# A change to a kernel

A Trainium2 kernel in raw Bass. Each change is traced through the code before it is run; then its result is given, and at the end why.

## The inputs

From the reference program:

~~~python
kernel_name = 'mk_conv_attn_hybrid_d2_conv_nhwc256_76ab5a'
~~~

The reference program's inputs, by name, type and shape:

~~~text
x: float32 [2, 64, 64, 256]
L0_conv_W_lk: float32 [256, 256]
L0_conv_W_rk: float32 [256, 256]
L0_conv_W_lv: float32 [256, 256]
L0_conv_W_rv: float32 [256, 256]
L0_conv_W_out: float32 [256, 256]
L0_conv_ln_agg_g: float32 [256]
L0_conv_ln_agg_b: float32 [256]
L0_conv_W1: float32 [256, 512]
L0_conv_b1: float32 [512]
L0_conv_W2: float32 [512, 256]
L0_conv_b2: float32 [256]
L0_conv_ln2_g: float32 [256]
L0_conv_ln2_b: float32 [256]
L1_attn_Wq: float32 [256, 256]
L1_attn_bq: float32 [256]
L1_attn_Wk: float32 [256, 256]
L1_attn_bk: float32 [256]
L1_attn_Wv: float32 [256, 256]
L1_attn_bv: float32 [256]
L1_ffn_U_i: float32 [256, 256]
L1_ffn_V_i: float32 [256, 256]
L1_ffn_b_i: float32 [256]
L1_ffn_U_f: float32 [256, 256]
L1_ffn_V_f: float32 [256, 256]
L1_ffn_b_f: float32 [256]
L1_ffn_U_c: float32 [256, 256]
L1_ffn_V_c: float32 [256, 256]
L1_ffn_b_c: float32 [256]
L1_ffn_U_o: float32 [256, 256]
L1_ffn_V_o: float32 [256, 256]
L1_ffn_b_o: float32 [256]
~~~

## The kernel

This version passes the check below. Parts that the changes do not touch are left out, as marked.

~~~python
from contextlib import ExitStack
import numpy as np
import concourse.bass as bass
# ... lines 4 to 9 stand in the diff
P = 128
B, N, D = 2, 64, 256
H = 8
DK = D // H
G = 2
HG = H // G
T = N * N
KT = D // P
LN_EPS = 1e-5
class Phase:
    def __init__(self, nc, stack, name):
        self.nc, self.stack, self.name, self.sems = nc, stack, name, []
        stack.callback(self.clear)
    def clear(self):
        with self.nc.Block() as block:
            @block.sync
            def _(sp):
                for sem in self.sems:
                    sp.sem_clear(sem)
    def sb(self, name, shape, dtype=F32):
        return self.stack.enter_context(self.nc.sbuf_tensor(f"{self.name}_{name}", shape, dtype))
    def ps(self, name, shape):
        return self.stack.enter_context(self.nc.psum_tensor(f"{self.name}_{name}", shape, F32))
    def sem(self, name):
        self.sems.append(self.stack.enter_context(self.nc.semaphore(f"{self.name}_{name}")))
        return self.sems[-1]
HEAD = 32
def start_at_head(nc, sems):
    with nc.Block() as block:
        @block.sync
        def _(sp):
            for sem in sems:
                sp.sem_inc(sem, HEAD)
def k_rows(w):
    return w.rearrange("(k p) n -> p k n", p=P)
def scores_phase(nc, b, x, w_lk, w_rk, ident_d, att):
    with ExitStack() as stack:
        ph = Phase(nc, stack, f"sc{b}")
        ident = ph.sb("ident", [P, P])
        wlk = ph.sb("wlk", [P, KT, D])
        wrk = ph.sb("wrk", [P, KT, D])
        lkT = ph.sb("lkT", [P, G, T])
        rkT = ph.sb("rkT", [P, G, T])
        BLK = 512
        NBLK = T // BLK
        with ExitStack() as inner:
# ... lines 56 to 58 left out
            psT = pj.ps("psT", [P, KT, BLK])
            psP = pj.ps("psP", [P, 2 * G, BLK])
            w_in = pj.sem("w_in")
            x_in = [pj.sem(f"x_in{s}") for s in range(2)]
            turned = pj.sem("turned")
# ... lines 64 to 66 left out
            start_at_head(nc, [turned, xT_done, projected, stored])
            with nc.Block() as block:
                @block.sync
                def _(sp):
                    sp.dma_start(ident[:, :], ident_d).then_inc(w_in, 16)
                    sp.dma_start(wlk[:, :, :], k_rows(w_lk)).then_inc(w_in, 16)
                    sp.dma_start(wrk[:, :, :], k_rows(w_rk)).then_inc(w_in, 16)
                    xb = x[b].rearrange("x a d -> (x a) d")
                    with sp.Fori(0, NBLK // 2) as i:
                        for s in range(2):
                            n = i * 2 + s
                            sp.wait_ge(turned, HEAD + n - 1)
                            sp.dma_start(xin[:, s], xb[bass.ds(n * BLK, BLK), :].rearrange("(t p) d -> p t d", p=P)).then_inc(x_in[s], 16)
                @block.tensor
                def _(pe):
                    pe.wait_ge(w_in, 48)
                    with pe.Fori(0, NBLK // 2) as i:
                        for s in range(2):
# ... lines 85 to 87 left out
                            for k in range(KT):
                                for t in range(BLK // P):
                                    mm = pe.transpose(psT[:, k, t * P:(t + 1) * P], xin[:, s, t, k * P:(k + 1) * P], ident[:, :])
                            mm.then_inc(turned, 1)
                            pe.wait_ge(xT_done, HEAD + n + 1)
                            for j in range(2 * G):
                                w, g = (wlk, wrk)[j // G], j % G
                                pe.wait_ge(stored, HEAD + (n - 1) * (2 * G) + j + 1)
                                for k in range(KT):
                                    mm = pe.matmul(psP[:, j, :], w[:, k, g * P:(g + 1) * P], xT[:, s, k, :], start=(k == 0), stop=(k == KT - 1))
                                mm.then_inc(projected, 1)
                @block.scalar
                def _(act):
                    with act.Fori(0, NBLK // 2) as i:
                        for s in range(2):
                            n = i * 2 + s
                            act.wait_ge(turned, HEAD + n + 1)
                            act.wait_ge(projected, HEAD + (n - 1) * (2 * G))
                            nc.scalar.copy(xT[:, s], psT[:, :, :]).then_inc(xT_done, 1)
                @block.vector
                def _(dve):
                    with dve.Fori(0, NBLK // 2) as i:
                        for s in range(2):
                            n = i * 2 + s
                            for j in range(2 * G):
                                dst = (lkT, rkT)[j // G]
                                dve.wait_ge(projected, HEAD + n * (2 * G) + j + 1)
                                nc.vector.tensor_copy(dst[:, j % G, bass.ds(n * BLK, BLK)], psP[:, j, :]).then_inc(stored, 1)
        with ExitStack() as inner:
# ... lines 117 to 134 left out
            shifted = sm.sem("shifted")
# ... lines 136 to 145 left out
            with nc.Block() as block:
                @block.gpsimd
                def _(pool):
                    with pool.Fori(0, NA // 2) as i:
                        for s in range(2):
                            n = i * 2 + s
                            pool.wait_ge(scored, HEAD + n - 1)
                            for g in range(G):
                                nc.gpsimd.tensor_copy(lks[:, s, g], lk_v[:, g, bass.ds(n * AB, AB), :]).then_inc(lk_cut, 1)
                @block.tensor
                def _(pe):
                    with pe.Fori(0, NA // 2) as i:
                        for s in range(2):
# ... lines 159 to 162 left out
                            for a in range(AB):
                                for g in range(G):
                                    for h in range(HG):
                                        r = slice(h * DK, (h + 1) * DK)
                                        mm = pe.matmul(psS[g * N:(g + 1) * N, s, h, a * N:(a + 1) * N], lks[r, s, g, a, :], rks[r, s, g, a, :],
                                                       start=True, stop=True, tile_position=(h * DK, g * N))
                            mm.then_inc(scored, 1)
# ... lines 170 to 221 left out
def mix_phase(nc, b, x, w_lv, w_rv, ident_d, sel_d, mask_d, att, o_d):
    with ExitStack() as stack:
        ph = Phase(nc, stack, f"mx{b}")
        ident = ph.sb("ident", [P, P])
# ... lines 226 to 231 left out
        with ExitStack() as inner:
            rp = Phase(nc, inner, f"rp{b}")
            psT = rp.ps("psT", [P, 2, 512])
            psR = rp.ps("psR", [P, 2, 512])
            w_in = rp.sem("w_in")
            x_in = [rp.sem(f"x_in{s}") for s in range(2)]
            turned = rp.sem("turned")
# ... lines 239 to 256 left out
                    def turn(n, s, i):
                        pe.wait_ge(x_in[s], i * 32 + 32)
                        pe.wait_ge(xT_done, HEAD + n - 1)
                        for k in range(KT):
                            mm = pe.transpose(psT[:, s, k * P:(k + 1) * P], xin[:, s, k * P:(k + 1) * P], ident[:, :])
                        mm.then_inc(turned, 1)
# ... lines 263 to 293 left out
        with ExitStack() as inner:
            mp = Phase(nc, inner, f"mp{b}")
            YB = 8
            NYB = N // YB
            ZS = 4
# ... lines 299 to 303 left out
            Z = mp.sb("Z", [P, ZS, YB, D])
            cut = mp.sb("cut", [P, 2, 4, D])
            oS = mp.sb("oS", [P, 2, D])
            psT = mp.ps("psT", [P, 512])
# ... lines 308 to 313 left out
            zeroed = mp.sem("zeroed")
            psO_clear = mp.sem("psO_clear")
            turned = mp.sem("turned")
# ... lines 317 to 336 left out
                    def load(n, s):
                        sp.wait_ge(turned, HEAD + n - 1)
                        sp.dma_start(xin[:, s, :], x[b, bass.ds(n * 2, 2)].rearrange("x a d -> (x a) d")).then_inc(x_in[s], 16)
                        sp.wait_ge(gathered, HEAD + (n - 1) * NQ)
                        for c in range(2):
                            sp.dma_start(pair[c * N:(c + 1) * N, s, c], att[b, bass.ds(n * 2 + c, 1)].rearrange("o a (h y) -> (o a) h y", y=N)).then_inc(a_in[s], 16)
# ... lines 343 to 356 left out
                    def turn(n, s, r):
                        pe.wait_ge(x_in[s], r * 16 + 16)
                        pe.wait_ge(xT_done, HEAD + n)
                        for k in range(KT):
                            mm = pe.transpose(psT[:, k * P:(k + 1) * P], xin[:, s, k * P:(k + 1) * P], ident[:, :])
                        mm.then_inc(turned, 1)
# ... lines 363 to 388 left out
                    def step(n, s, r, first=False, last=False):
                        for c in range(NQ):
                            if c == 0:
                                pe.wait_ge(a_in[s], r * 32 + 32)
                            mix(n, s, c)
                            if c > 0:
                                gather(n, c - 1)
                            elif not first:
                                gather(n - 1, NQ - 1)
                            if c == 1 and not last:
                                turn(n + 1, 1 - s, r + s)
                            if c == 2 and not last:
                                lv(n + 1, 1 - s)
                        if last:
                            gather(n, NQ - 1)
# ... lines 404 to 436 left out
                    def step(n, s, r, first=False, last=False):
                        cut_heads(n, 0)
                        if not first:
                            keep_o(n - 1, 1 - s, r)
                        cut_heads(n, 1)
                        if not last:
                            keep_xT(n + 1, 1 - s)
                        cut_heads(n, 2)
                        if not last:
                            keep_lv(n + 1, 1 - s)
                        cut_heads(n, 3)
# ... lines 448 to 488 left out
        ph = Phase(nc, stack, "de")
        ident = ph.sb("ident", [P, P])
# ... lines 491 to 498 left out
        hT = ph.sb("hT", [P, 2, KT, P])
# ... lines 500 to 518 left out
        w_in = ph.sem("w_in")
# ... lines 520 to 569 left out
                def turn(dst, src, blocks, done):
                    for k in range(blocks):
                        mm = pe.transpose(dst[:, k * P:(k + 1) * P], src[:, k * P:(k + 1) * P], ident[:, :])
                    mm.then_inc(done, 1)
                def product(dst, lhsT, w, blocks, done):
                    for k in range(blocks):
                        mm = pe.matmul(dst, lhsT[:, k, :], w[:, k, :], start=(k == 0), stop=(k == blocks - 1))
                    mm.then_inc(done, 1)
# ... lines 578 to 701 left out
def attention_phase(nc, b, t_d, xlT_d, wqT, bq, wkT, bk, wvT, bv, ident_d, t2_d):
    NT = T // P
    BLK = 512
    NBLK = T // BLK
    KB = BLK // P
    with ExitStack() as stack:
        ph = Phase(nc, stack, f"at{b}")
        ident = ph.sb("ident", [P, P])
# ... lines 710 to 720 left out
            w_in = pj.sem("w_in")
# ... lines 722 to 778 left out
        with ExitStack() as inner:
# ... lines 780 to 782 left out
            S = ap.sb("S", [P, 2, NBLK, BLK])
# ... lines 784 to 790 left out
            tin = ap.sb("tin", [P, 2, D])
            t2 = ap.sb("t2", [P, 2, D])
            psS = ap.ps("psS", [P, 4, BLK])
            psT = ap.ps("psT", [P, 2, BLK])
# ... lines 795 to 802 left out
            shifted = ap.sem("shifted")
            exped = ap.sem("exped")
            turned = ap.sem("turned")
# ... lines 806 to 820 left out
            with nc.Block() as block:
                @block.sync
                def _(sp):
                    def load(n, s):
                        sp.wait_ge(added, HEAD + n - 1)
                        sp.dma_start(tin[:, s, :], t_d[b, bass.ds(n * P, P), :]).then_inc(t_in[s], 16)
                    def save(n, s):
                        sp.wait_ge(added, HEAD + n + 1)
                        sp.dma_start(t2_d[b, bass.ds(n * P, P), :], t2[:, s, :]).then_inc(t2_out[s], 16)
# ... lines 830 to 847 left out
                def _(pe):
# ... lines 849 to 855 left out
                    def turn(n, s, c):
                        pe.wait_ge(exped, HEAD + n * C + c + 1)
                        pe.wait_ge(pT_kept, HEAD + n * C + c - 1)
                        for t in range(KB):
                            mm = pe.transpose(psT[:, c % 2, t * P:(t + 1) * P], S[:, s, c, t * P:(t + 1) * P], ident[:, :])
                        mm.then_inc(turned, 1)
                    def weigh(n, s, c):
# ... lines 863 to 865 left out
                        for t in range(KB):
                            mm = pe.matmul(psO[:, s, 0:D], pT[:, c % 2, t, :], v[:, c * KB + t, :],
                                           start=(c == 0 and t == 0), stop=(c == C - 1 and t == KB - 1))
                        mm.then_inc(weighed, 1)
                    def body(n, s, r, ahead):
                        for step in range(C + 4):
                            if ahead and step < C:
                                score(n + 1, 1 - s, step)
                            if 3 <= step < C + 3:
                                turn(n, s, step - 3)
                            if 4 <= step:
                                weigh(n, s, step - 4)
# ... lines 878 to 881 left out
                def _(act):
# ... lines 883 to 890 left out
                    def body(n, s, r, ahead):
                        exponent(n, s, 0)
                        for c in range(C):
                            if c + 1 < C:
                                exponent(n, s, c + 1)
                            if ahead:
                                keep(n + 1, 1 - s, c)
# ... lines 898 to 901 left out
                def _(dve):
                    def most(n, s, c):
                        dve.wait_ge(kept, HEAD + n * C + c + 1)
                        nc.vector.tensor_reduce(mx[:, s, c:c + 1], S[:, s, c, :], AX_X, ALU.max).then_inc(maxed, 1)
                    def bias(n, s):
# ... lines 907 to 909 left out
                        nc.vector.tensor_scalar(shift[:, s, :], top[:, s, :], -SCALE, None, ALU.mult).then_inc(shifted, 1)
                    def keep_pT(n, s, c):
                        dve.wait_ge(turned, HEAD + n * C + c + 1)
                        dve.wait_ge(weighed, HEAD + n * C + c - 1)
                        nc.vector.tensor_copy(pT[:, c % 2], psT[:, c % 2, :].rearrange("p (t q) -> p t q", t=KB)).then_inc(pT_kept, 1)
                    def finish(n, s, r):
                        nc.vector.tensor_reduce(den[:, s, :], part[:, s, :], AX_X, ALU.add).then_inc(summed, 1)
# ... lines 917 to 920 left out
                        dve.wait_ge(t_in[s], r * 16 + 16)
                        dve.wait_ge(t2_out[s], HEAD + r * 16)
                        nc.vector.scalar_tensor_tensor(out=t2[:, s, :], in0=psO[:, s, 0:D], scalar=rden[:, s, :], in1=tin[:, s, :],
                                                       op0=ALU.mult, op1=ALU.add).then_inc(added, 1)
                    def body(n, s, r, ahead):
                        for step in range(C + 3):
                            if ahead and step < C:
                                most(n + 1, 1 - s, step)
                                if step == C - 1:
                                    bias(n + 1, 1 - s)
                            if step >= 3:
                                keep_pT(n, s, step - 3)
                        finish(n, s, r)
# ... lines 934 to 937 left out
def gates_phase(nc, t2_d, u, bg, ident_d, xg_d):
    NT = B * T // P
    GW = 3 * D
    with ExitStack() as stack:
        ph = Phase(nc, stack, "ga")
        ident = ph.sb("ident", [P, P])
# ... lines 944 to 946 left out
        tin = ph.sb("tin", [P, 2, D])
        xl = ph.sb("xl", [P, 2, D])
        xT = ph.sb("xT", [P, 2, KT, P])
        xg = ph.sb("xg", [P, 2, GW])
# ... lines 951 to 954 left out
        psT = ph.ps("psT", [P, 2, 512])
        psG = ph.ps("psG", [P, 2, 1024])
        w_in, eps_set, passed = ph.sem("w_in"), ph.sem("eps_set"), ph.sem("passed")
        t_in = [ph.sem(f"t_in{s}") for s in range(2)]
        g_out = [ph.sem(f"g_out{s}") for s in range(2)]
        stated, aggregated, rooted, inverted, normed, turned, xT_kept, made, biased = (
            ph.sem(n) for n in "stated aggregated rooted inverted normed turned xT_kept made biased".split())
        start_at_head(nc, [stated, aggregated, rooted, inverted, normed, turned, xT_kept, made, biased] + g_out)
        loads = [(ident[:, :], ident_d)] + [(w[:, :, j * D:(j + 1) * D], k_rows(u[j])) for j in range(3)] + [
            (bias[:, j * D:(j + 1) * D], bg[j].rearrange("(o n) -> o n", o=1).broadcast_to([P, D])) for j in range(3)]
        def iterations(eng, body):
            for i in range(4):
                body(i, i % 2, i // 2, lambda k, i=i: i - 2 * k >= 0)
            with eng.Fori(2, NT // 2) as r:
                for s in range(2):
                    body(r * 2 + s, s, r, lambda k: True)
            for i in range(NT, NT + 4):
                body(i, i % 2, i // 2, lambda k, i=i: i - 2 * k < NT)
        with nc.Block() as block:
            @block.sync
            def _(sp):
                for dst, src in loads:
                    sp.dma_start(dst, src).then_inc(w_in, 16)
                def body(i, s, r, live):
                    if live(0):
                        sp.wait_ge(normed, HEAD + i - 1)
                        sp.dma_start(tin[:, s, :], t2_d.rearrange("b t d -> (b t) d")[bass.ds(i * P, P), :]).then_inc(t_in[s], 16)
                    if live(2):
                        n = i - 4
                        sp.wait_ge(biased, HEAD + n + 1)
                        sp.dma_start(xg_d.rearrange("b t d -> (b t) d")[bass.ds(n * P, P), :], xg[:, s, :]).then_inc(g_out[s], 16)
                iterations(sp, body)
# ... lines 987 to 989 left out
            def _(pe):
                def body(i, s, r, live):
                    if live(1):
# ... lines 993 to 995 left out
                        for k in range(KT):
                            mm = pe.transpose(psT[:, s, k * P:(k + 1) * P], xl[:, s, k * P:(k + 1) * P], ident[:, :])
                        mm.then_inc(turned, 1)
                    if live(2):
# ... lines 1000 to 1002 left out
                        for lo, hi in ((0, 512), (512, GW)):
                            for k in range(KT):
                                mm = pe.matmul(psG[:, s, lo:hi], xT[:, s, k, :], w[:, k, lo:hi], start=(k == 0), stop=(k == KT - 1))
                        mm.then_inc(made, 1)
                pe.wait_ge(w_in, 16 * len(loads))
                iterations(pe, body)
            @block.scalar
            def _(act):
                def body(i, s, r, live):
                    if live(0):
                        act.wait_ge(aggregated, HEAD + i + 1)
                        nc.scalar.activation(std[:, s, :], mv[:, s, 1:2], ACT.Sqrt, bias=eps[:, :]).then_inc(rooted, 1)
                    if live(1):
                        n = i - 2
                        act.wait_ge(turned, HEAD + n + 1)
                        act.wait_ge(made, HEAD + n - 1)
                        nc.scalar.copy(xT[:, s], psT[:, s, 0:D].rearrange("p (k t) -> p k t", k=KT)).then_inc(xT_kept, 1)
                act.wait_ge(eps_set, 1)
                iterations(act, body)
            @block.vector
            def _(dve):
                def body(i, s, r, live):
                    if live(0):
                        dve.wait_ge(t_in[s], r * 16 + 16)
                        nc.vector.bn_stats(stats[:, s, :], tin[:, s]).then_inc(stated, 1)
                        dve.wait_ge(stated, HEAD + i + 1)
                        dve.sem_inc(passed, 1)
                        nc.vector.bn_aggr(mv[:, s, :], stats[:, s, :]).then_inc(aggregated, 1)
                    if live(2):
                        n = i - 4
                        dve.wait_ge(made, HEAD + n + 1)
                        dve.wait_ge(g_out[s], HEAD + (r - 2) * 16)
                        nc.vector.tensor_tensor(xg[:, s, :], psG[:, s, 0:GW], bias[:, :], ALU.add).then_inc(biased, 1)
                    if live(0):
                        dve.wait_ge(rooted, HEAD + i + 1)
                        nc.vector.reciprocal(rstd[:, s, :], std[:, s, :]).then_inc(inverted, 1)
                        dve.wait_ge(inverted, HEAD + i + 1)
                        dve.wait_ge(turned, HEAD + i - 1)
                        nc.vector.tensor_scalar(xl[:, s, :], tin[:, s, :], mv[:, s, 0:1], rstd[:, s, :], ALU.subtract, ALU.mult).then_inc(normed, 1)
                nc.vector.memset(eps[:, :], LN_EPS).then_inc(eps_set, 1)
# ... lines 1043 to 1281 stand in the diff
    mask = np.zeros((P, H), np.float32)
    for j in range(4):
        for xx in range(2):
            for h in range(H):
                p = 32 * j + 8 * xx + h
                mask[p, h] = 1.0
                for q in range(4):
                    sel[p, q, 8 * q + 2 * j + xx] = 1.0
    return {"ident": ident, "sel": sel, "mask": mask}
# ... lines 1291 to 1293 left out
def build(nc, aps, out, kind):
    att = nc.dram_tensor("att", (B, N, N, H * N), F32, kind=kind).ap()
    o_d = nc.dram_tensor("o", (B, N // 2, 2 * N, D), F32, kind=kind).ap()
    t_d = nc.dram_tensor("t", (B, T, D), F32, kind=kind).ap()
    xlT_d = nc.dram_tensor("xlT", (KT, P, B * T), F32, kind=kind).ap()
    t2_d = nc.dram_tensor("t2", (B, T, D), F32, kind=kind).ap()
    xg_d = nc.dram_tensor("xg", (B, T, 3 * D), F32, kind=kind).ap()
    x, ident = aps["x"], aps["ident"]
    w = {n: aps["L0_conv_" + n] for n in _L0}
    for b in range(B):
        scores_phase(nc, b, x, w["W_lk"], w["W_rk"], ident, att)
    for b in range(B):
        mix_phase(nc, b, x, w["W_lv"], w["W_rv"], ident, aps["sel"], aps["mask"], att, o_d)
    dense_phase(nc, x, o_d, w["W_out"], w["ln_agg_g"], w["ln_agg_b"], w["W1"], w["b1"], w["W2"], w["b2"], w["ln2_g"], w["ln2_b"], ident, t_d, xlT_d)
    for b in range(B):
        attention_phase(nc, b, t_d, xlT_d, aps["WqT"], aps["L1_attn_bq"], aps["WkT"], aps["L1_attn_bk"], aps["WvT"], aps["L1_attn_bv"], ident, t2_d)
    gates_phase(nc, t2_d, [aps["L1_ffn_U_" + g] for g in _GATES], [aps["L1_ffn_b_" + g] for g in _GATES], ident, xg_d)
    recurrent_phase(nc, xg_d, [aps["L1_ffn_V_" + g] for g in _GATES], ident, t2_d, out)
def kernel(**inputs):
# ... lines 1313 to 1316 left out
    given = {n: _np.ascontiguousarray(inputs[n]) for n in ["x"] + ["L0_conv_" + n for n in _L0] + ["L1_attn_" + n for n in _L1]
             + ["L1_ffn_" + m + "_" + g for m in ("U", "V", "b") for g in _GATES]}
    for n in ("q", "k", "v"):
        given[f"W{n}T"] = _np.ascontiguousarray(inputs[f"L1_attn_W{n}"].T)
    given.update(constants())
    nc = _bacc.Bacc("TRN2", target_bir_lowering=False, num_devices=1)
    arrays, aps = {}, {}
    for name, a in given.items():
# ... lines 1325 to 1330 stand in the diff
~~~

## The check

Each version is built for the chip and then run in the instruction-level simulator with its race detector on. The run must end, and the outputs must be finite and agree with the reference within bounds. A version can fail by a data race, a semaphore race, a deadlock, NaN or inf, wrong values, a read of memory that it has not written, or a refusal by the build. The simulator fills memory that was never written with NaN and refuses most reads of bytes that still belong to an earlier tile.

## Change 1, to the kernel above

~~~diff
--- before.py
+++ after.py
@@ -4,6 +4,7 @@
 from concourse import mybir
 F32 = mybir.dt.float32
 I32 = mybir.dt.int32
+F32R = mybir.dt.float32r
 ALU = mybir.AluOpType
 ACT = mybir.ActivationFunctionType
 AX_X = mybir.AxisListType.X
@@ -1043,239 +1044,245 @@
                 dve.wait_ge(w_in, 16 * len(loads))
                 iterations(dve, body)
 def recurrent_phase(nc, xg_d, v_d, ident_d, t2_d, out):
-    CHUNKS = P // B
-    L = T // CHUNKS
-    WARM = 48
+    L = T // P
     SAME = 2.0 ** -18
     GW = 3 * D
+    TURNS = (L + 1, L)
     with ExitStack() as stack:
         ph = Phase(nc, stack, "re")
         ident = ph.sb("ident", [P, P])
         w = ph.sb("w", [P, KT, GW])
-        hT = ph.sb("hT", [P, 2, KT, P])
-        h = ph.sb("h", [P, 2, D])
-        c = ph.sb("c", [P, 2, D])
-        hc = ph.sb("hc", [P, 2, D])
-        ig = ph.sb("ig", [P, 2, D])
-        tc = ph.sb("tc", [P, 2, D])
-        z = ph.sb("z", [P, 2, GW])
-        gate = ph.sb("gate", [P, 2, GW])
-        xg = ph.sb("xg", [P, 2, GW])
-        tin = ph.sb("tin", [P, 2, D])
-        os = ph.sb("os", [P, 2, D])
-        start = ph.sb("start", [P, 2, D])
-        shifted = ph.sb("shifted", [P, 2, D])
-        gap = ph.sb("gap", [P, 2 * D])
+        w_hi = ph.sb("w_hi", [P, KT, GW], F32R)
+        w_lo = ph.sb("w_lo", [P, KT, GW], F32R)
+        h_hi = ph.sb("h_hi", [P, B, KT, P], F32R)
+        h_lo = ph.sb("h_lo", [P, B, KT, P], F32R)
+        h = ph.sb("h", [P, B, D])
+        c = ph.sb("c", [P, B, D])
+        hc = ph.sb("hc", [P, B, D])
+        ig = ph.sb("ig", [P, B, D])
+        tc = ph.sb("tc", [P, B, D])
+        z = ph.sb("z", [P, B, GW])
+        gate = ph.sb("gate", [P, B, GW])
+        xg = ph.sb("xg", [P, B, 2, GW])
+        tin = ph.sb("tin", [P, B, 2, D])
+        os = ph.sb("os", [P, B, 2, D])
+        start = ph.sb("start", [P, 2, B, D])
+        moved = ph.sb("moved", [P, 2, B, D])
+        gap = ph.sb("gap", [P, 2 * B * D])
         most = ph.sb("most", [P, 1])
         most1 = ph.sb("most1", [1, 1])
         again = ph.sb("again", [1, 1], I32)
-        psA = ph.ps("psA", [P, 512])
-        psB = ph.ps("psB", [P, 512])
-        psT = ph.ps("psT", [P, 512])
+        number = ph.sb("number", [1, 1], I32)
+        psA = [ph.ps(f"psA{g}", [P, 512]) for g in range(B)]
+        psB = [ph.ps(f"psB{g}", [P, 512]) for g in range(B)]
+        psT = [ph.ps(f"psT{g}", [P, 512]) for g in range(B)]
         psM = ph.ps("psM", [P, 512])
         sem = ph.sem
         w_in = sem("w_in")
-        xg_in = [sem(f"xg_in{s}") for s in range(2)]
-        t_in = [sem(f"t_in{s}") for s in range(2)]
-        outed = [sem(f"outed{s}") for s in range(2)]
+        xg_in = [[sem(f"xg_in{g}{s}") for s in range(2)] for g in range(B)]
+        t_in = [[sem(f"t_in{g}{s}") for s in range(2)] for g in range(B)]
+        outed = [[sem(f"outed{g}{s}") for s in range(2)] for g in range(B)]
         ends_in = sem("ends_in")
-        q = {n: sem(n) for n in ("ig_made o_made turned hT_kept ig_added o_added i_ready g_ready o_ready ig_ready c_ready "
-                                 "tanh_ready h_ready hc_ready os_ready started cleared gapped gap_max gap_turned gap_most judged decided").split()}
+        per_group = ("ig_made o_made turned hi_ready hT_ready ig_added o_added i_ready g_ready o_ready ig_ready c_ready "
+                     "tanh_ready h_ready hc_ready os_ready").split()
+        q = [{n: sem(f"{n}{g}") for n in per_group} for g in range(B)]
+        w_hi_ready, w_lo_ready, zeroed, started, gapped, gap_max, gap_turned, gap_most, judged, decided = (
+            sem(n) for n in "w_hi_ready w_lo_ready zeroed started gapped gap_max gap_turned gap_most judged decided".split())
         seen = {e: sem(f"seen_{e}") for e in ("sp", "pe", "act", "dve", "pool")}
-        start_at_head(nc, list(q.values()) + list(seen.values()) + xg_in + t_in + outed + [ends_in])
-        x_rows = xg_d.rearrange("b (n s) d -> (b n) s d", s=L)
-        t_rows = t2_d.rearrange("b (n s) d -> (b n) s d", s=L)
-        out_rows = out.rearrange("b x y d -> (b x y) d").rearrange("(r s) d -> r s d", s=L)
-        def sweeps(eng, name, sweep):
-            with eng.Fori(0, CHUNKS) as k:
-                eng.wait_ge(q["decided"], HEAD + k + 1)
-                eng.sem_inc(seen[name], 1)
-                more = eng.value_load(again[0:1, 0:1], min_val=0, max_val=1)
-                with eng.If(more > 0):
-                    sweep(k)
-                if name == "dve":
-                    eng.sem_inc(q["decided"], 1)
+        start_at_head(nc, [v for d in q for v in d.values()] + [v for l in xg_in + t_in + outed for v in l]
+                      + [ends_in, zeroed, started, gapped, gap_max, gap_turned, gap_most, judged, decided])
+        rows = lambda a: a.rearrange("b (n s) d -> b n s d", s=L)
+        x_rows, t_rows, out_rows = rows(xg_d), rows(t2_d), rows(out.rearrange("b x y d -> b (x y) d"))
+        def at(v, step):
+            return v[:, bass.ds(step, 1), :].rearrange("n o d -> n (o d)")
+        def runs(eng, name, run):
+            run(0, False)
+            eng.wait_ge(decided, HEAD + 1)
+            with eng.While(lambda: eng.value_load(again[0:1, 0:1], min_val=0, max_val=1) > 0):
+                k = eng.value_load(number[0:1, 0:1], min_val=1, max_val=P + 1)
+                run(k, True)
+                if name != "dve":
+                    eng.wait_ge(decided, k + 1 + HEAD)
+                    eng.sem_inc(seen[name], 1)
+        def steps(eng, body, first=0):
+            with eng.Fori(first, L // 2) as r:
+                for s in range(2):
+                    body(r * 2 + s, s, r)
         with nc.Block() as block:
             @block.sync
             def _(sp):
-                def load(count, s, step, full, r):
-                    sp.wait_ge(q["o_added"], HEAD + count - 1)
-                    sp.dma_start(xg[:, s, :], x_rows[:, bass.ds(step, 1), :].rearrange("r o d -> r (o d)")).then_inc(xg_in[s], 16)
+                def load(k, g, n, s, full):
+                    sp.wait_ge(q[g]["o_added"], k * L + n - 1 + HEAD)
+                    sp.dma_start(xg[:, g, s, :], at(x_rows[g], n)).then_inc(xg_in[g][s], 16)
                     if full:
-                        sp.wait_ge(q["os_ready"], HEAD + count - WARM - 1)
-                        sp.dma_start(tin[:, s, :], t_rows[:, bass.ds(step, 1), :].rearrange("r o d -> r (o d)")).then_inc(t_in[s], 16)
-                def save(count, s, step):
-                    sp.wait_ge(q["os_ready"], HEAD + count - WARM + 1)
-                    sp.dma_start(out_rows[:, bass.ds(step, 1), :].rearrange("r o d -> r (o d)"), os[:, s, :]).then_inc(outed[s], 16)
-                def move_ends(steps):
-                    sp.wait_ge(q["h_ready"], HEAD + steps)
-                    sp.wait_ge(q["cleared"], HEAD + 1)
-                    last = 1
-                    for j, buf in enumerate((h, c)):
-                        for b in range(B):
-                            lo, hi = b * CHUNKS, (b + 1) * CHUNKS
-                            sp.dma_start(shifted[lo + 1:hi, j, :], buf[lo:hi - 1, last, :]).then_inc(ends_in, 16)
-                def prepare():
-                    sp.dma_start(ident[:, :], ident_d).then_inc(w_in, 16)
-                    for j in range(3):
-                        sp.dma_start(w[:, :, j * D:(j + 1) * D], k_rows(v_d[j])).then_inc(w_in, 16)
-                def warm():
-                    with sp.Fori(0, WARM // 2) as i:
-                        for s in range(2):
-                            load(i * 2 + s, s, i * 2 + s + L - WARM, False, i)
-                    move_ends(WARM)
-                def sweep(k):
-                    base = k * L + WARM
-                    load(base, 0, 0, True, None)
-                    load(base + 1, 1, 1, True, None)
-                    with sp.Fori(0, L // 2 - 1) as i:
-                        for s in range(2):
-                            save(base + i * 2 + s, s, i * 2 + s)
-                            load(base + i * 2 + s + 2, s, i * 2 + s + 2, True, None)
+                        sp.wait_ge(q[g]["os_ready"], (k - 1) * L + n - 1 + HEAD)
+                        sp.dma_start(tin[:, g, s, :], at(t_rows[g], n)).then_inc(t_in[g][s], 16)
+                def save(k, g, n, s):
+                    sp.wait_ge(q[g]["os_ready"], (k - 1) * L + n + 1 + HEAD)
+                    sp.dma_start(at(out_rows[g], n), os[:, g, s, :]).then_inc(outed[g][s], 16)
+                def run(k, full):
                     for s in range(2):
-                        save(base + L - 2 + s, s, L - 2 + s)
-                    move_ends(base + L)
-                    for s in range(2):
-                        sp.wait_ge(outed[s], (k * (L // 2) + L // 2) * 16 + HEAD)
-                    sp.sem_inc(seen["sp"], 1)
-                prepare()
-                warm()
-                sweeps(sp, "sp", sweep)
+                        for g in range(B):
+                            load(k, g, s, s, full)
+                    with sp.Fori(0, L // 2 - 1) as r:
+                        for s in range(2):
+                            for g in range(B):
+                                if full:
+                                    save(k, g, r * 2 + s, s)
+                                load(k, g, r * 2 + s + 2, s, full)
+                    if full:
+                        for s in range(2):
+                            for g in range(B):
+                                save(k, g, L - 2 + s, s)
+                    for g in range(B):
+                        sp.wait_ge(q[g]["h_ready"], k * (L + 1) + L + 1 + HEAD)
+                        for j, buf in enumerate((h, c)):
+                            sp.dma_start(moved[1:P, j, g, :], buf[0:P - 1, g, :]).then_inc(ends_in, 16)
+                    if full:
+                        for g in range(B):
+                            for s in range(2):
+                                sp.wait_ge(outed[g][s], k * (L // 2) * 16 + HEAD)
+                                sp.sem_inc(seen["sp"], 1)
+                sp.dma_start(ident[:, :], ident_d).then_inc(w_in, 16)
+                for j in range(3):
+                    sp.dma_start(w[:, :, j * D:(j + 1) * D], k_rows(v_d[j])).then_inc(w_in, 16)
+                sp.wait_ge(zeroed, HEAD + 2)
+                runs(sp, "sp", run)
             @block.tensor
             def _(pe):
-                def turn(src):
+                def turn(g):
                     for j in range(KT):
-                        mm = pe.transpose(psT[:, j * P:(j + 1) * P], src[:, j * P:(j + 1) * P], ident[:, :])
-                    mm.then_inc(q["turned"], 1)
-                def step(count, turns, s):
-                    pe.wait_ge(q["hT_kept"], HEAD + turns + 1)
-                    for dst, lo, hi, done in ((psA, 0, 512, "ig_made"), (psB, 512, GW, "o_made")):
-                        for j in range(KT):
-                            mm = pe.matmul(dst[:, 0:hi - lo], hT[:, s, j, :], w[:, j, lo:hi], start=(j == 0), stop=(j == KT - 1))
-                        mm.then_inc(q[done], 1)
-                    pe.wait_ge(q["h_ready"], HEAD + count + 1)
-                    turn(h[:, s])
-                def prepare():
-                    pe.wait_ge(w_in, 64)
-                def warm():
-                    pe.wait_ge(q["started"], HEAD + 1)
-                    turn(start[:, 0])
-                    with pe.Fori(0, WARM // 2) as i:
-                        for s in range(2):
-                            step(i * 2 + s, i * 2 + s, s)
-                def sweep(k):
-                    pe.wait_ge(q["hT_kept"], k * (L + 1) + WARM + 1 + HEAD)
-                    turn(start[:, 0])
-                    with pe.Fori(0, L // 2) as i:
-                        for s in range(2):
-                            step(k * L + WARM + i * 2 + s, k * (L + 1) + WARM + 1 + i * 2 + s, s)
-                    pe.wait_ge(q["gap_max"], HEAD + k + 1)
-                    pe.transpose(psM[0:1, 0:P], most[:, :], ident[:, :]).then_inc(q["gap_turned"], 1)
-                prepare()
-                warm()
-                sweeps(pe, "pe", sweep)
+                        mm = pe.transpose(psT[g][:, j * P:(j + 1) * P], h[:, g, j * P:(j + 1) * P], ident[:, :])
+                    mm.then_inc(q[g]["turned"], 1)
+                def product(g, dst, lo, hi, done):
+                    terms = [(a, b, j) for j in range(KT) for a, b in ((h_hi, w_hi), (h_hi, w_lo), (h_lo, w_hi))]
+                    for i, (a, b, j) in enumerate(terms):
+                        mm = pe.matmul(dst[:, 0:hi - lo], a[:, g, j, :], b[:, j, lo:hi], start=(i == 0), stop=(i == len(terms) - 1))
+                    mm.then_inc(q[g][done], 1)
+                def run(k, full):
+                    def step(n, s, r):
+                        for g in range(B):
+                            o = 1 - g
+                            pe.wait_ge(q[g]["hT_ready"], k * TURNS[g] + n + 1 + HEAD)
+                            product(g, psA[g], 0, 512, "ig_made")
+                            pe.wait_ge(q[o]["h_ready"], k * (L + 1) + n + (1, 2)[g] + HEAD)
+                            turn(o)
+                            product(g, psB[g], 512, GW, "o_made")
+                    pe.wait_ge(q[0]["h_ready"], k * (L + 1) + 1 + HEAD)
+                    turn(0)
+                    steps(pe, step)
+                    if full:
+                        pe.wait_ge(gap_max, HEAD + k)
+                        pe.transpose(psM[0:1, 0:P], most[:, :], ident[:, :]).then_inc(gap_turned, 1)
+                pe.wait_ge(w_in, 64)
+                pe.wait_ge(w_lo_ready, 1)
+                runs(pe, "pe", run)
             @block.scalar
             def _(act):
-                def keep_hT(turns, s):
-                    act.wait_ge(q["turned"], HEAD + turns + 1)
-                    nc.scalar.copy(hT[:, s], psT[:, 0:D].rearrange("p (k t) -> p k t", k=KT)).then_inc(q["hT_kept"], 1)
-                def step(count, turns, s):
-                    act.wait_ge(q["ig_added"], HEAD + count + 1)
-                    nc.scalar.activation(gate[:, s, 0:D], z[:, s, 0:D], ACT.Sigmoid).then_inc(q["i_ready"], 1)
-                    nc.scalar.activation(gate[:, s, D:2 * D], z[:, s, D:2 * D], ACT.Tanh).then_inc(q["g_ready"], 1)
-                    act.wait_ge(q["o_added"], HEAD + count + 1)
-                    nc.scalar.activation(gate[:, s, 2 * D:GW], z[:, s, 2 * D:GW], ACT.Sigmoid).then_inc(q["o_ready"], 1)
-                    act.wait_ge(q["c_ready"], HEAD + count + 1)
-                    nc.scalar.activation(tc[:, s], c[:, s], ACT.Tanh).then_inc(q["tanh_ready"], 1)
-                    keep_hT(turns + 1, 1 - s)
-                def warm():
-                    keep_hT(0, 0)
-                    with act.Fori(0, WARM // 2) as i:
-                        for s in range(2):
-                            step(i * 2 + s, i * 2 + s, s)
-                def sweep(k):
-                    keep_hT(k * (L + 1) + WARM + 1, 0)
-                    with act.Fori(0, L // 2) as i:
-                        for s in range(2):
-                            step(k * L + WARM + i * 2 + s, k * (L + 1) + WARM + 1 + i * 2 + s, s)
-                warm()
-                sweeps(act, "act", sweep)
+                def run(k, full):
+                    def tanh_c(g, n):
+                        act.wait_ge(q[g]["c_ready"], k * (L + 1) + n + 2 + HEAD)
+                        nc.scalar.activation(tc[:, g], c[:, g], ACT.Tanh).then_inc(q[g]["tanh_ready"], 1)
+                    def keep_hi(g, n):
+                        act.wait_ge(q[g]["turned"], k * TURNS[g] + n + 1 + HEAD)
+                        nc.scalar.copy(h_hi[:, g], psT[g][:, 0:D].rearrange("p (k t) -> p k t", k=KT)).then_inc(q[g]["hi_ready"], 1)
+                    def step(n, s, r, first=False):
+                        for g in range(B):
+                            o = 1 - g
+                            if not (first and g == 0):
+                                tanh_c(o, n - 1 + g)
+                            keep_hi(o, n + g)
+                            act.wait_ge(q[g]["ig_added"], k * L + n + 1 + HEAD)
+                            nc.scalar.activation(gate[:, g, 0:D], z[:, g, 0:D], ACT.Sigmoid).then_inc(q[g]["i_ready"], 1)
+                            nc.scalar.activation(gate[:, g, D:2 * D], z[:, g, D:2 * D], ACT.Tanh).then_inc(q[g]["g_ready"], 1)
+                            act.wait_ge(q[g]["o_added"], k * L + n + 1 + HEAD)
+                            nc.scalar.activation(gate[:, g, 2 * D:GW], z[:, g, 2 * D:GW], ACT.Sigmoid).then_inc(q[g]["o_ready"], 1)
+                    keep_hi(0, 0)
+                    step(0, 0, 0, first=True)
+                    step(1, 1, 0)
+                    steps(act, step, 1)
+                    tanh_c(1, L - 1)
+                runs(act, "act", run)
             @block.vector
             def _(dve):
-                def step(count, r, s):
-                    dve.wait_ge(xg_in[s], (r + 1) * 16 + HEAD)
-                    dve.wait_ge(q["ig_made"], HEAD + count + 1)
-                    nc.vector.tensor_tensor(z[:, s, 0:512], psA[:, :], xg[:, s, 0:512], ALU.add).then_inc(q["ig_added"], 1)
-                    dve.wait_ge(q["o_made"], HEAD + count + 1)
-                    nc.vector.tensor_tensor(z[:, s, 512:GW], psB[:, 0:GW - 512], xg[:, s, 512:GW], ALU.add).then_inc(q["o_added"], 1)
-                    dve.wait_ge(q["g_ready"], HEAD + count + 1)
-                    nc.vector.tensor_tensor(ig[:, s], gate[:, s, 0:D], gate[:, s, D:2 * D], ALU.mult).then_inc(q["ig_ready"], 1)
-                    dve.wait_ge(q["hc_ready"], HEAD + count + 1)
-                    dve.wait_ge(q["ig_ready"], HEAD + count + 1)
-                    nc.vector.tensor_tensor(c[:, s], ig[:, s], hc[:, s], ALU.add).then_inc(q["c_ready"], 1)
-                    dve.wait_ge(q["tanh_ready"], HEAD + count + 1)
-                    nc.vector.tensor_tensor(h[:, s], gate[:, s, 2 * D:GW], tc[:, s], ALU.mult).then_inc(q["h_ready"], 1)
-                def prepare():
-                    nc.vector.memset(start[:, :, :], 0.0).then_inc(q["started"], 1)
-                    nc.vector.memset(shifted[:, :, :], 0.0).then_inc(q["cleared"], 1)
-                def warm():
-                    with dve.Fori(0, WARM // 2) as i:
-                        for s in range(2):
-                            step(i * 2 + s, i, s)
-                    dve.wait_ge(ends_in, HEAD + 64)
-                    nc.vector.tensor_copy(start[:, :, :], shifted[:, :, :]).then_inc(q["started"], 1)
-                    dve.wait_ge(q["started"], HEAD + 2)
-                    nc.vector.memset(again[:, :], 1).then_inc(q["decided"], 1)
-                def sweep(k):
-                    with dve.Fori(0, L // 2) as i:
-                        for s in range(2):
-                            step(k * L + WARM + i * 2 + s, k * (L // 2) + i + WARM // 2, s)
-                    dve.wait_ge(ends_in, k * 64 + 128 + HEAD)
-                    nc.vector.tensor_tensor(gap[:, :], shifted[:, :, :].rearrange("p j d -> p (j d)"), start[:, :, :].rearrange("p j d -> p (j d)"),
-                                            ALU.subtract).then_inc(q["gapped"], 1)
-                    dve.wait_ge(q["gapped"], HEAD + k + 1)
-                    nc.vector.tensor_reduce(most[:, :], gap[:, :], AX_X, ALU.max, apply_absolute_value=True).then_inc(q["gap_max"], 1)
-                    nc.vector.tensor_copy(start[:, :, :], shifted[:, :, :]).then_inc(q["started"], 1)
-                    dve.wait_ge(q["gap_turned"], HEAD + k + 1)
-                    nc.vector.tensor_reduce(most1[:, :], psM[0:1, 0:P], AX_X, ALU.max).then_inc(q["gap_most"], 1)
-                    dve.wait_ge(q["gap_most"], HEAD + k + 1)
-                    nc.vector.tensor_scalar(again[:, :], most1[:, :], SAME, None, ALU.is_gt).then_inc(q["judged"], 1)
-                    dve.wait_ge(q["judged"], HEAD + k + 1)
-                    dve.sem_inc(seen["dve"], 1)
-                prepare()
-                warm()
-                sweeps(dve, "dve", sweep)
+                def run(k, full):
+                    def cell(g, n):
+                        dve.wait_ge(q[g]["hc_ready"], k * (L + 1) + n + 1 + HEAD)
+                        dve.wait_ge(q[g]["ig_ready"], k * L + n + 1 + HEAD)
+                        nc.vector.tensor_tensor(c[:, g], ig[:, g], hc[:, g], ALU.add).then_inc(q[g]["c_ready"], 1)
+                        if full:
+                            dve.wait_ge(q[g]["os_ready"], (k - 1) * L + n + HEAD)
+                        dve.wait_ge(q[g]["tanh_ready"], k * L + n + 1 + HEAD)
+                        nc.vector.tensor_tensor(h[:, g], gate[:, g, 2 * D:GW], tc[:, g], ALU.mult).then_inc(q[g]["h_ready"], 1)
+                    def keep_lo(g, n):
+                        dve.wait_ge(q[g]["hi_ready"], k * TURNS[g] + n + 1 + HEAD)
+                        nc.vector.tensor_tensor(h_lo[:, g], psT[g][:, 0:D].rearrange("p (k t) -> p k t", k=KT), h_hi[:, g],
+                                                ALU.subtract).then_inc(q[g]["hT_ready"], 1)
+                    def step(n, s, r, first=False):
+                        for g in range(B):
+                            o = 1 - g
+                            if not (first and g == 0):
+                                cell(o, n - 1 + g)
+                            dve.wait_ge(xg_in[g][s], (k * (L // 2) + r + 1) * 16 + HEAD)
+                            dve.wait_ge(q[g]["ig_made"], k * L + n + 1 + HEAD)
+                            nc.vector.tensor_tensor(z[:, g, 0:512], psA[g][:, :], xg[:, g, s, 0:512], ALU.add).then_inc(q[g]["ig_added"], 1)
+                            keep_lo(o, n + g)
+                            dve.wait_ge(q[g]["o_made"], k * L + n + 1 + HEAD)
+                            nc.vector.tensor_tensor(z[:, g, 512:GW], psB[g][:, 0:GW - 512], xg[:, g, s, 512:GW], ALU.add).then_inc(q[g]["o_added"], 1)
+                            dve.wait_ge(q[g]["g_ready"], k * L + n + 1 + HEAD)
+                            nc.vector.tensor_tensor(ig[:, g], gate[:, g, 0:D], gate[:, g, D:2 * D], ALU.mult).then_inc(q[g]["ig_ready"], 1)
+                    for g in range(B):
+                        nc.vector.tensor_copy(c[:, g], start[:, 1, g]).then_inc(q[g]["c_ready"], 1)
+                        nc.vector.tensor_copy(h[:, g], start[:, 0, g]).then_inc(q[g]["h_ready"], 1)
+                    keep_lo(0, 0)
+                    step(0, 0, 0, first=True)
+                    step(1, 1, 0)
+                    steps(dve, step, 1)
+                    cell(1, L - 1)
+                    dve.wait_ge(ends_in, k * 64 + 64 + HEAD)
+                    if full:
+                        flat = "p j g d -> p (j g d)"
+                        nc.vector.tensor_tensor(gap[:, :], moved[:, :, :, :].rearrange(flat), start[:, :, :, :].rearrange(flat),
+                                                ALU.subtract).then_inc(gapped, 1)
+                        dve.wait_ge(gapped, HEAD + k)
+                        nc.vector.tensor_reduce(most[:, :], gap[:, :], AX_X, ALU.max, apply_absolute_value=True).then_inc(gap_max, 1)
+                    nc.vector.tensor_copy(start[:, :, :, :], moved[:, :, :, :]).then_inc(started, 1)
+                    if full:
+                        dve.wait_ge(gap_turned, HEAD + k)
+                        nc.vector.tensor_reduce(most1[:, :], psM[0:1, 0:P], AX_X, ALU.max).then_inc(gap_most, 1)
+                        dve.wait_ge(gap_most, HEAD + k)
+                        nc.vector.tensor_scalar(again[:, :], most1[:, :], SAME, None, ALU.is_gt)
+                    else:
+                        nc.vector.memset(again[:, :], 1)
+                    dve.wait_ge(started, k + 2 + HEAD)
+                    nc.vector.tensor_scalar(number[:, :], number[:, :], 1, None, ALU.add).then_inc(judged, 1)
+                    dve.wait_ge(judged, k + 1 + HEAD)
+                    dve.sem_inc(decided, 1)
+                nc.vector.memset(start[:, :, :, :], 0.0).then_inc(started, 1)
+                nc.vector.memset(number[:, :], 0).then_inc(zeroed, 1)
+                nc.vector.memset(moved[:, :, :, :], 0.0).then_inc(zeroed, 1)
+                dve.wait_ge(w_in, 64)
+                nc.vector.tensor_copy(w_hi[:, :, :], w[:, :, :]).then_inc(w_hi_ready, 1)
+                dve.wait_ge(w_hi_ready, 1)
+                nc.vector.tensor_tensor(w_lo[:, :, :], w[:, :, :], w_hi[:, :, :], ALU.subtract).then_inc(w_lo_ready, 1)
+                runs(dve, "dve", run)
             @block.gpsimd
             def _(pool):
-                def product(hv, cv, s):
-                    nc.gpsimd.tensor_tensor(hc[:, s], hv, cv, ALU.mult).then_inc(q["hc_ready"], 1)
-                def warm():
-                    pool.wait_ge(q["started"], HEAD + 1)
-                    product(start[:, 0], start[:, 1], 0)
-                    with pool.Fori(0, WARM // 2 - 1) as i:
-                        for s in range(2):
-                            pool.wait_ge(q["h_ready"], HEAD + i * 2 + s + 1)
-                            product(h[:, s], c[:, s], 1 - s)
-                    pool.wait_ge(q["h_ready"], HEAD + WARM - 1)
-                    product(h[:, 0], c[:, 0], 1)
-                def sweep(k):
-                    def give(i, s):
-                        pool.wait_ge(t_in[s], (k * (L // 2) + i + 1) * 16 + HEAD)
-                        pool.wait_ge(outed[s], (k * (L // 2) + i) * 16 + HEAD)
-                        nc.gpsimd.tensor_tensor(os[:, s], h[:, s], tin[:, s], ALU.add).then_inc(q["os_ready"], 1)
-                    product(start[:, 0], start[:, 1], 0)
-                    with pool.Fori(0, L // 2 - 1) as i:
-                        for s in range(2):
-                            pool.wait_ge(q["h_ready"], k * L + WARM + i * 2 + s + 1 + HEAD)
-                            product(h[:, s], c[:, s], 1 - s)
-                            give(i, s)
-                    pool.wait_ge(q["h_ready"], k * L + WARM + L - 1 + HEAD)
-                    product(h[:, 0], c[:, 0], 1)
-                    give(L // 2 - 1, 0)
-                    pool.wait_ge(q["h_ready"], k * L + WARM + L + HEAD)
-                    give(L // 2 - 1, 1)
-                warm()
-                sweeps(pool, "pool", sweep)
+                def run(k, full):
+                    def product(g, n):
+                        pool.wait_ge(q[g]["h_ready"], k * (L + 1) + n + 1 + HEAD)
+                        nc.gpsimd.tensor_tensor(hc[:, g], h[:, g], c[:, g], ALU.mult).then_inc(q[g]["hc_ready"], 1)
+                    def step(n, s, r):
+                        for g in range(B):
+                            product(g, n + 1)
+                            if full:
+                                pool.wait_ge(t_in[g][s], ((k - 1) * (L // 2) + r + 1) * 16 + HEAD)
+                                pool.wait_ge(outed[g][s], ((k - 1) * (L // 2) + r) * 16 + HEAD)
+                                nc.gpsimd.tensor_tensor(os[:, g, s], h[:, g], tin[:, g, s], ALU.add).then_inc(q[g]["os_ready"], 1)
+                    for g in range(B):
+                        product(g, 0)
+                    steps(pool, step)
+                runs(pool, "pool", run)
 def constants():
     ident = np.eye(P, dtype=np.float32)
     sel = np.zeros((P, 4, 32), np.float32)
@@ -1325,6 +1332,6 @@
         arrays[f"in_{name}"] = a
         aps[name] = nc.dram_tensor(f"in_{name}", a.shape, _mybir.dt.from_np(a.dtype), kind="ExternalInput").ap()
     out = nc.dram_tensor("out_0", (B, N, N, D), _mybir.dt.float32, kind="ExternalOutput").ap()
-    build(nc, aps, out, "Internal")
+    build(nc, aps, out, "ExternalOutput")
     r = _run(nc, [arrays], core_ids=[0])
     return r.results[0]["out_0"]
~~~

### Trace

1. The hunks, in order.
   - Hunk 1 adds the name `F32R`.
   - Hunk 2 rewrites `recurrent_phase`. `L` goes from 64 to T // P = 32, and the two batches become groups g = 0, 1 of 128 chunks each.
   - Buffers lose the step slot and gain a group: `h`, `c`, `hc`, `ig`, `tc`, `z`, `gate`. New ones are `w_hi`, `w_lo`, `h_hi`, `h_lo`, `moved` and `number`.
   - PSUM is `psA`, `psB`, `psT` per group plus `psM`, 7 banks of 8.
   - Semaphores become per group. The sweep loop becomes `run(0, False)` followed by a `While` on `again`.
   - Hunk 3 makes the intermediate DRAM tensors `ExternalOutput`.

2. Do the shapes fit? `x_rows[g]` is [128, 32, 768], and `at` gives [128, 768], matching `xg[:, g, s, :]`. `h_hi[:, g]` is [128, 2, 128], matching `psT[g][:, 0:D]` rearranged. `psB` takes 768 - 512 = 256 columns. Each product is at most 512 fp32, one bank. The narrow operands are written by ACT and DVE into `F32R` tensors before use. What rounding that gives, the Trainium skill does not say; the low parts are formed by subtracting the stored high parts.

3. The loop counters. Run 0 waits `judged` at 1 + HEAD, `number` becomes 1, and `decided` becomes HEAD + 1. All engines wait `decided, HEAD + 1`. In run 1, k = 1, the non-DVE engines wait k + 1 + HEAD = HEAD + 2, which DVE supplies. `started` is 1 after the memset and 2 after run 0, matching `k + 2`. `again` carries no increment, but the following write of `number` on the same FIFO engine carries `judged`, and `decided` follows that. The counts are consistent.

4. Could DVE rewrite `again` while another engine still loads it, since nothing waits for `seen`? Before the rewrite in run k, DVE has waited on `xg_in` (SP), `gap_turned` (PE), `g_ready` (ACT) and `hc_ready` (Pool). Each comes from an engine that loaded the flag earlier in its own program. Those waits order the rewrite.

5. The first steps for deadlock. DVE copies `start` into `c[0]`, `h[0]`, `c[1]`, `h[1]`, so `h_ready` is 1 in each group. PE turns group 0, ACT `keep_hi(0, 0)`, DVE `keep_lo(0, 0)`, and `hT_ready[0]` reaches 1. PE forms `psA[0]`, waits `h_ready[1]` at 1, turns group 1, then forms `psB[0]`. ACT reaches `keep_hi(1, 0)` before its gates, and DVE adds `z` and then does `keep_lo(1, 0)`. At g = 1, ACT's `tanh_c(0, 0)` needs `c_ready[0]` = 2, given by `cell(0, 0)`, which needs `hc_ready[0]` = 1 from `product(0, 0)`. The circle does not close on itself.

6. Middle trip, n = 10, group 0: can PSUM or single-slot buffers be overwritten early? PE writes `psA[0]` after `hT_ready[0]`; in DVE order that `keep_lo` follows the earlier reads of `psA[0]` and `psB[0]`. `psT[0]` is rewritten after `h_ready[0]`, later on DVE than `keep_lo`, which itself waited for ACT's `hi_ready`. `h_hi[0]` is rewritten after the next turn, which PE issues after both previous group 0 products, and PE finishes matmuls in program order. `z` and `gate` are covered by `tanh_ready`. `c[0]` in `cell` waits for `hc_ready`, so Pool has read the old value. Inside a run the single slots hold.

7. Last trip of a run, n = 31, on Pool. `product(g, n + 1)` issues `product(0, 32)` and `product(1, 32)`, so 33 products per run, matching `k * (L + 1)`. These last two read `h[:, g]` and `c[:, g]` after `h_ready` 33. Which DVE line waits for them? The last cells are `cell(0, 31)` and `cell(1, 31)`, waiting `hc_ready` at n + 1 = 32, which is the product numbered 31. No cell of that run waits for 33.

8. What stands between those reads and the next run's overwrite? At the next run's start DVE executes `nc.vector.tensor_copy(c[:, g], start[:, 1, g])` and the `h` copy with no preceding `hc_ready` wait. In a full run, SP first does `save(k, g, L - 2 + s, s)`, waiting for the final `os_ready`. Pool increments that after its product, and only then does SP issue the move DMAs. DVE's `ends_in` wait therefore covers Pool at the end of full runs.

9. Run 0 has `full` false. SP does no save, Pool makes no `os`, and DVE's `os_ready` wait in `cell` is absent. SP's moves wait only for `h_ready` at 33. DVE's end of run 0 waits `ends_in` at 64 + HEAD, `started` at 2 and `judged` at 1, none raised by Pool. PE and ACT never wait on Pool directly; their chains reach it only through `cell`, up to product 31. Pool itself waits for `decided`, but DVE does not wait for Pool's `seen`.

10. So with k = 0, Pool's `product(0, 32)` reads `c[:, 0]` and `h[:, 0]`, and run 1 on DVE writes the same bytes with no semaphore path between them; group 1 is the same. The DMA round trip would usually let Pool finish first, but that is time, not order. The Trainium skill's architecture page calls the engines independent processors, synchronised only through semaphores. The removed warm loop ended at `product(h[:, 0], c[:, 0], 1)`, whose result the last warm step consumed, so it left no trailing read.

11. Remaining places. `moved` is cleared under `zeroed` before SP writes rows 1 to 127. Its next DMA waits for the following run's `h_ready`, after DVE's copy to `start`. `xg` slots are freed by `o_added` n - 1, and `tin` slots by `os_ready`. `w_hi_ready` and `w_lo_ready` are absent from the head list but are waited for at plain 1. The DRAM kind leaves the addresses' use unchanged.

12. Weighing. The counts, shapes and inner-run ordering hold. The fault is the trailing Pool product of run 0 against DVE's reload of `c` and `h` in run 1. Run 1 is always entered because run 0 sets `again` to 1, so the unordered pair exists on every execution. Values would probably still be right, because the product is unused and the delay is long. The forecast is a data race reported there.

Verdict before the run: it fails with a data race (chance of passing: 27 in 100).

### Result

The version failed with a data race.

~~~text
RaceCondition: Single-core race (core 0)
WRITE(re_c) without proper synchronization with prior op READ(re_c) which is Pool instruction #693, but this WRITE is only synchronized with Pool instructions through #692.
Prior Instruction I-12008 :  PL TensorTensor wait:S[re_h_ready0]>=R[Pool_tmp_12005] out=[dt.float32@re_hc_set:[[512, 128], [1, 256]]] in=[dt.float32@re_h_set:[[512, 128], [1, 256]], dt.float32@re_c_set:[[512, 128], [1, 256]]] op=AluOpType.mult  update:S[re_hc_ready0]++1
Current Instruction I-11737 : DVE TensorCopy out=[dt.float32@re_c_set:[[512, 128], [1, 256]]] in=[dt.float32@re_start_set+512:[[1024, 128], [1, 256]]]  update:S[re_c_ready0]++1
~~~

## Why change 1 failed

Another version passed the same check. Against the failing version (the hunks that bear on the fault; 7 others are left out):

~~~diff
--- before.py
+++ after.py
@@ -1232,6 +1234,8 @@
                             dve.wait_ge(q[g]["g_ready"], k * L + n + 1 + HEAD)
                             nc.vector.tensor_tensor(ig[:, g], gate[:, g, 0:D], gate[:, g, D:2 * D], ALU.mult).then_inc(q[g]["ig_ready"], 1)
                     for g in range(B):
+                        dve.wait_ge(q[g]["hc_ready"], k * (L + 1) + HEAD)
+                        dve.wait_ge(q[g]["os_ready"], k * L + HEAD)
                         nc.vector.tensor_copy(c[:, g], start[:, 1, g]).then_inc(q[g]["c_ready"], 1)
                         nc.vector.tensor_copy(h[:, g], start[:, 0, g]).then_inc(q[g]["h_ready"], 1)
                     keep_lo(0, 0)
~~~

The pair is a Pool `product` (I-12008, reading `c` and `h` of group 0) and the DVE copy `nc.vector.tensor_copy(c[:, g], start[:, 1, g])` (I-11737; `start` offset 512 is j = 1, g = 0). It carries no wait.

Pool forms 33 products per group and run: `product(g, 0)`, then `product(g, n + 1)` for n = 0 to 31. `cell(g, 31)` waits only for the 32nd. In run 0 the last Pool operation DVE waits for is the 32nd product of group 1; the next one Pool issues is the 33rd of group 0. That fits "through #692" and "#693", though the message does not name the run, so run 0 into run 1 is likely. There `full` is false: no `os` add exists, and SP's moves wait for `h_ready`, not for Pool. In full runs SP's `save` waits for the last `os_ready` before the moves.

The repair's `dve.wait_ge(q[g]["hc_ready"], k * (L + 1) + HEAD)` asks for 33 + HEAD in run 1. That puts the reload after run 0's last product of the group, which removes the reported pair. The `os_ready` wait beside it asks for 32 + HEAD in run 1; run 0 of the failing version raises no `os_ready`, so left-out hunks must change that count.

The deciding rule, from the message and the overview page: engines order only through semaphores. The overlap is possible on a chip, but only the checker objects to the outcome: the 33rd product is never consumed, since run 1's first cell waits for the 34th, which overwrites `hc` (by the code; not run).

The trace in hindsight. The forecast was right. Steps 7 to 10 decided it: 33 products, `cell` waiting for 32, and no Pool wait at the end of run 0. The counts recompute: 33 + HEAD for the last product's `h_ready`, 64 + HEAD for `ends_in`.

Step 6 errs in "`z` and `gate` are covered by `tanh_ready`". That holds for `z`, which DVE rewrites; `gate` is rewritten by ACT, which itself raises `tanh_ready`, and is covered by ACT's `ig_added` wait, raised after DVE's reads of `gate`.

The result settles the question of step 8: nothing orders the reload of `c` after that Pool read. Step 12's "Values would probably still be right" was not run, though the unused product supports it. No step rests on left-out lines.

To carry over. When a loop's producer runs one trip more than its consumer, and the first pass omits the work that later passes use, check who waits for that last unused operation before its inputs are reloaded for the next pass.
